# A change to a kernel

A Trainium2 kernel in raw Bass. Each change is traced through the code before it is run; then its result is given, and at the end why.

## The inputs

From the reference program:

~~~python
kernel_name = 'mk_perceiver_d2_seqx_r4_5978d6'
~~~

The reference program's inputs, by name, type and shape:

~~~text
x: float32 [2, 256, 256]
ctx_1024: float32 [2, 4096, 256]
fside_1x1xSxS2_0: float32 [1, 1, 256, 4096]
L0_xattn_Wq: float32 [256, 512]
L0_xattn_Wk: float32 [256, 512]
L0_xattn_Wv: float32 [256, 512]
L0_xattn_Wo: float32 [512, 256]
L0_xattn_bo: float32 [256]
L0_attn_Wq: float32 [256, 256]
L0_attn_Wk: float32 [256, 256]
L0_attn_Wv: float32 [256, 256]
L0_attn_Wb: float32 [256, 4]
L0_attn_Wgamma: float32 [256, 4]
L0_attn_rot_logit: float32 [4]
L0_attn_conv_q: float32 [256, 4]
L0_attn_conv_k: float32 [256, 4]
L0_attn_conv_v: float32 [256, 4]
L0_attn_o_norm_w: float32 [64]
L0_attn_Wo: float32 [256, 256]
L0_attn_frac_conv_w: float32 [4, 256, 2]
L0_attn_frac_gate_w: float32 [256, 1]
L0_attn_frac_gate_b: float32 [1]
L0_attn_mixer_norm_w: float32 [256]
L0_ffn_router_W: float32 [256, 15]
L0_ffn_router_b: float32 [15]
L0_ffn_sW1: float32 [256, 256]
L0_ffn_sb1: float32 [256]
L0_ffn_sW2: float32 [256, 256]
L0_ffn_sb2: float32 [256]
L0_ffn_eW1: float32 [15, 256, 256]
L0_ffn_eb1: float32 [15, 256]
L0_ffn_eW2: float32 [15, 256, 256]
L0_ffn_eb2: float32 [15, 256]
L1_xattn_Wq: float32 [1024, 256]
L1_xattn_Wk: float32 [1024, 256]
L1_xattn_Wv: float32 [1024, 256]
L1_xattn_Wp: float32 [256, 1024]
L1_attn_wq: float32 [256, 256]
L1_attn_bq: float32 [256]
L1_attn_wk: float32 [256, 256]
L1_attn_bk: float32 [256]
L1_attn_wv: float32 [256, 256]
L1_attn_bv: float32 [256]
L1_attn_wo: float32 [256, 256]
L1_attn_bo: float32 [256]
L1_ffn_wf: float32 [256, 256]
L1_ffn_uf: float32 [256, 256]
L1_ffn_bf: float32 [256]
L1_ffn_wi: float32 [256, 256]
L1_ffn_ui: float32 [256, 256]
L1_ffn_bi: float32 [256]
L1_ffn_wc: float32 [256, 256]
L1_ffn_uc: float32 [256, 256]
L1_ffn_bc: float32 [256]
L1_ffn_wo: float32 [256, 256]
L1_ffn_uo: float32 [256, 256]
L1_ffn_bo: float32 [256]
L1_ffn_in_c: float32 [256]
~~~

## The kernel

This version passes the check below. Parts that the changes do not touch are left out, as marked.

~~~python
from contextlib import ExitStack
import numpy as np
import concourse.bass as bass
from concourse import mybir
F32 = mybir.dt.float32
F32R = mybir.dt.float32r
I32 = mybir.dt.int32
ALU = mybir.AluOpType
ACT = mybir.ActivationFunctionType
AX = mybir.AxisListType
P = 128
FREE = 1
B, S, D, S2 = 2, 256, 256, 4096
T = B * S // P
DC = D // P
LN_EPS = 1e-5
class Core:
    def __init__(self, nc, stack):
        self.nc, self.stack = nc, stack
        self.ps = stack.enter_context(nc.psum_tensor("ps", [P, 8, 512], F32))
        self.X = self.sb("X", [P, T, D])
        self.XN = self.sb("XN", [P, T, D])
        self.XNT = self.sb("XNT", [P, DC, T * P])
        self.ident = self.sb("ident", [P, P])
        self.ones = self.sb("ones", [P, P])
        self.eps = self.sb("eps", [P, 1])
# ... lines 27 to 34 left out
    def sb(self, name, shape, dtype=F32):
        return self.stack.enter_context(self.nc.sbuf_tensor(name, shape, dtype))
    def sem(self, name):
        return self.stack.enter_context(self.nc.semaphore(name))
def start(nc, c, x_in):
    x_loaded, cleared = c.sem("x_loaded"), c.sem("ident_cleared")
    with nc.Block() as block:
# ... lines 42 to 46 left out
        def _(dve):
            dve.memset(c.ones[:, :], 1.0)
            dve.memset(c.eps[:, :], LN_EPS)
# ... lines 50 to 61 left out
def norm_scalar(c, act, k):
    act.wait_ge(c.ln_var, T * (k + 1))
    act.activation(c.deviation[:, :], c.moments[:, :, 1], ACT.Sqrt, bias=c.eps[:, 0:1]).then_inc(c.ln_std, 1)
def norm_vector_rows(c, dve, k):
# ... lines 66 to 68 left out
    for t in range(T):
        dve.tensor_scalar(c.XN[:, t, :], c.X[:, t, :], c.moments[:, t, 0:1], c.inverse[:, t:t + 1],
                          ALU.subtract, ALU.mult).then_inc(c.ln_rows, 1)
    dve.wait_ge(c.ln_turned, k + 1)
    dve.tensor_copy(c.XNT[:, :, :], c.ps[:, 0:DC, :]).then_inc(c.ln_ready, 1)
# ... lines 74 to 79 left out
def cross_attention(nc, c, k, tag, wqkv, w_out, b_out, ctx_t, bias, heads, scale):
    PAIRS, HD = heads // 2, 64
    START = c.iterations
    END = START + B * PAIRS
    c.iterations, batches_before = END, c.batches
    c.batches += B
    KC = 1024
    NKC = S2 // KC
# ... lines 88 to 90 left out
    NSC = 2 * NKC
    BY_ACT = (1, 3)
    EK = (2, 4, 4, 6, 7)
    EV = (2, 4, 6, 7)
    AHEAD = 3
    with ExitStack() as stack:
        def sb(name, shape, dtype=F32):
            return stack.enter_context(nc.sbuf_tensor(f"{tag}_{name}", shape, dtype))
        def sem(name):
            if name not in c.attention:
# ... lines 101 to 109 stand in the diff
        PH = sb("turned_hi", [P, 4, 2, S], F32R)
        PL = sb("turned_lo", [P, 4, 2, S], F32R)
        OT = sb("heads_out", [P, 2, S])
        BIAS = sb("bias", [P, 2, S2]) if bias is not None else None
        bo = sb("b_out", [1, D])
        top = sb("top", [P, 2, NKC])
        ntop = sb("ntop", [P, 2])
        part = sb("part", [P, 2, 2, NKC])
        total = sb("total", [P, 2, 2])
        share = sb("share", [P, 2, 2])
        turnstile = sb("turnstile", [P, NSC])
# ... lines 121 to 126 stand in the diff
        scores_kept, top_done, exp_done = sem("scores_kept"), sem("top_done"), sem("exp_done")
        total_done, share_done = sem("total_done"), sem("share_done")
        turned, turned_high, turned_low = sem("turned"), sem("turned_high"), sem("turned_low")
        weighed, o_kept = sem("weighed"), sem("o_kept")
        projected, x_added = sem("projected"), sem("x_added")
        b_done, b_added = sem("b_done"), sem("b_added")
        FREE_PLACES, FREE_BANKS = 4, AHEAD
        order = ([("keys", 0), ("keys", 1), ("queries", 0), ("keys", 2), ("keys", 3)] +
                 [("scores A", i) for i in range(NSC)] +
                 [("values", 0), ("values", 1), ("projected", 0), ("values", 2), ("values", 3)] +
                 [("scores B", i) for i in range(NSC)])
        def slot(kind, i=0):
            u = 2 * (order.index((kind, i)) % 2)
            return c.ps[:, u:u + 2, :].rearrange("p a n -> p (a n)")
        SCORES = ("scores A", "scores B")
        def row(m):
            return m // PAIRS - START // PAIRS
        def projection(head):
            return slot("projected")[:, 0:512] if head else slot("queries")[:, 512:1024]
        with nc.Block() as block:
            @block.sync
            def _(sync):
                def load_weights(m, pair):
                    sync.dma_start(W[:, :, :, :], wqkv[bass.ds(pair, 1), :, :, :, :].rearrange(
                        "o p a j n -> p (o a) j n")).then_inc(weights_in, 16)
                def load_w_out(m, pair):
                    sync.wait_ge(x_added, 4 * m + FREE)
                    sync.dma_start(WO[:, :, :], w_out[bass.ds(pair, 1), :, :, :].rearrange(
                        "o p a n -> p (o a) n")).then_inc(w_out_in, 16)
                for b in range(B):
                    m = START + b * PAIRS
# ... lines 158 to 160 left out
                    for j in range(NKC):
                        sync.dma_start(CT[:, :, j * KC:(j + 1) * KC],
                                       ctx_t[b, :, j * KC:(j + 1) * KC].rearrange("(i p) n -> p i n", p=P)
# ... lines 164 to 168 left out
                    with sync.Fori(1, PAIRS) as pair:
                        m = START + b * PAIRS + pair
                        sync.wait_ge(values_kept, NKC * m)
                        load_weights(m, pair)
                        load_w_out(m, pair)
            @block.gpsimd
            def _(pool):
                if START == 0:
                    pool.engine_nop().then_inc(weighed, FREE_PLACES)
# ... lines 178 to 183 stand in the diff
                    at = order.index((kind, i)) - 2
                    if first and at < 0:
                        return
                    what, n = order[at]
                    back = m if at >= 0 else m - 1
                    if what == "keys":
                        pe.wait_ge(keys_kept, NKC * back + n + 1)
# ... lines 191 to 197 stand in the diff
                        else:
                            pe.wait_ge(x_added, 4 * back + FREE)
                    else:
                        pe.wait_ge(scores_kept, 2 * NSC * back + NSC * SCORES.index(what) + n + 1)
                def keys(m, j, first=False):
                    take("keys", j, m, first)
                    if j == 0:
                        pe.wait_ge(weights_in, 16 * m + 16)
# ... lines 206 to 222 stand in the diff
                    pe.wait_ge(w_out_in, 16 * m + 16)
                    for qt in range(2):
                        last = pe.matmul(projection(head)[:, qt * D:(qt + 1) * D], OT[:, head, qt * P:(qt + 1) * P],
                                         WO[:, head, :], start=True, stop=True)
                    last.then_inc(projected, 1)
                def values(m, j, first=False):
                    take("values", j, m, first)
# ... lines 230 to 236 stand in the diff
                    take(SCORES[head], i, m)
                    chunk, qt = divmod(i, 2)
# ... lines 239 to 245 stand in the diff
                            last = pe.matmul(slot(SCORES[head], i)[:, h * 512:(h + 1) * 512],
                                             QS[:, half, head, qt * P:(qt + 1) * P], KS[:, head, at:at + 512],
                                             start=(half == 0), stop=(half == 1))
                    last.then_inc(scores_done, 1)
                def turn(m, head, g):
                    before = g - AHEAD if g >= AHEAD else max(n - NG for n in range(NG) if n % AHEAD == g)
                    pe.wait_ge(turned_low, 2 * NG * m + NG * head + before + 1 + FREE_BANKS)
                    if g % GC == 0:
                        pe.wait_ge(exp_done, 2 * NSC * m + NSC * head + 2 * (g // GC) + 2)
                    for kt in range(2):
                        for qt in range(2):
                            at = (2 * g + kt) * P
                            last = pe.transpose(c.ps[:, 4 + g % AHEAD, kt * S + qt * P:kt * S + (qt + 1) * P],
                                                E[:, qt, at:at + P], c.ident[:, :])
                    last.then_inc(turned, 1)
                def weigh(m, head, g):
# ... lines 262 to 267 left out
                    for kt in range(2):
                        for n, part_of in enumerate((PH, PL)):
                            last = pe.matmul(c.ps[:, 7, head * S:(head + 1) * S],
                                             VS[:, 2 * g + kt, head, :, :].rearrange("p a d -> p (a d)"),
                                             part_of[:, t % 4, kt, :], start=(g == 0 and kt == 0 and n == 0),
# ... lines 273 to 286 left out
                if b_out is not None:
                    pe.wait_ge(rest_in, 16)
                    pe.matmul(c.ps[:, 7, 0:D], c.ones[0:1, 0:P], bo[0:1, :], start=True, stop=True).then_inc(b_done, 1)
                for kind, j in order[:NKC + 1]:
                    if kind == "keys":
                        keys(START, j, first=True)
                    else:
                        queries(START, first=True)
                for i in range(NSC):
                    scores(START, 0, i)
                values(START, 0, first=True)
                values(START, 1, first=True)
                start_attending(START, 0)
                values(START, 2, first=True)
                values(START, 3, first=True)
                if b_out is not None:
                    pe.wait_ge(b_added, T)
                with pe.Fori(START, END - 1) as m:
                    attend(m, 0, lambda i: scores(m, 1, i))
                    keys(m + 1, 0)
                    keys(m + 1, 1)
                    start_attending(m, 1)
                    queries(m + 1)
                    project(m, 0)
                    keys(m + 1, 2)
                    keys(m + 1, 3)
# ... lines 313 to 320 left out
                m = END - 1
# ... lines 322 to 328 left out
            def _(act):
                def keys_hi(m, j):
                    act.wait_ge(keys_done, NKC * m + j + 1)
                    act.activation(KS[0:HD, 0, j * KC:(j + 1) * KC], slot("keys", j)[0:HD, :],
                                   ACT.Copy).then_inc(keys_high, 1)
                    if j in BY_ACT:
                        act.activation(KS[0:HD, 1, j * KC:(j + 1) * KC], slot("keys", j)[HD:P, :],
                                       ACT.Copy).then_inc(keys_high, 1)
                def values_hi(m, j):
                    act.wait_ge(values_done, NKC * m + j + 1)
                    act.activation(VS[:, j * (KC // P):(j + 1) * (KC // P), :, 0, :],
                                   slot("values", j).rearrange("p (n h d) -> p n h d", h=2, d=HD),
# ... lines 341 to 348 stand in the diff
                        act.wait_ge(top_done, 2 * m + head + 1)
                    at = E[:, qt, chunk * KC:(chunk + 1) * KC]
                    act.activation(at, at, ACT.Exp, bias=ntop[:, qt:qt + 1],
                                   accum_out=part[:, head, qt, chunk:chunk + 1]).then_inc(exp_done, 1)
                def turned_hi(m, head, g):
                    t = NG * head + g
                    act.wait_ge(turned, 2 * NG * m + t + 1)
                    act.wait_ge(weighed, 2 * NG * m + t + FREE_PLACES - 3)
                    act.activation(PH[:, t % 4, :, :].rearrange("p a n -> p (a n)"), c.ps[:, 4 + g % AHEAD, :],
                                   ACT.Copy).then_inc(turned_high, 1)
                def output(m, head):
                    act.wait_ge(weighed, 2 * NG * m + NG * (head + 1) + FREE_PLACES)
                    act.activation(OT[:, head, :], c.ps[:, 7, head * S:(head + 1) * S], ACT.Copy).then_inc(o_kept, 1)
# ... lines 362 to 383 left out
                for kind, j in order[:NKC + 1]:
                    if kind == "keys":
                        keys_hi(START, j)
                    else:
                        queries_hi(START)
                exponentials_and_values(START)
                with act.Fori(START, END - 1) as m:
# ... lines 391 to 407 left out
                m = END - 1
# ... lines 409 to 414 left out
            def _(dve):
                def keys_lo(m, j):
                    at = slice(j * KC, (j + 1) * KC)
                    src = slot("keys", j)
                    if j not in BY_ACT:
                        dve.wait_ge(keys_done, NKC * m + j + 1)
                        dve.tensor_copy(KS[0:HD, 1, at], src[HD:P, :]).then_inc(keys_high_b, 1)
                    act_parts = (NKC + len(BY_ACT)) * m + j + sum(n < j for n in BY_ACT)
                    dve.wait_ge(keys_high, act_parts + 1)
                    dve.tensor_tensor(KS[HD:P, 0, at], src[0:HD, :], KS[0:HD, 0, at].bitcast(F32), ALU.subtract)
                    if j in BY_ACT:
                        dve.wait_ge(keys_high, act_parts + 2)
                    else:
                        dve.wait_ge(keys_high_b, (NKC - len(BY_ACT)) * m + j + 1 - sum(n < j for n in BY_ACT))
                    dve.tensor_tensor(KS[HD:P, 1, at], src[HD:P, :], KS[0:HD, 1, at].bitcast(F32),
                                      ALU.subtract).then_inc(keys_kept, 1)
                def values_lo(m, j):
                    kts = slice(j * (KC // P), (j + 1) * (KC // P))
                    dve.wait_ge(values_high, NKC * m + j + 1)
                    dve.tensor_tensor(VS[:, kts, :, 1, :],
                                      slot("values", j).rearrange("p (n h d) -> p n h d", h=2, d=HD),
# ... lines 436 to 445 stand in the diff
                    at = E[:, qt, chunk * KC:(chunk + 1) * KC]
                    peak = top[:, qt, chunk:chunk + 1]
                    if bias is None:
                        ins = dve.tensor_scalar(at, slot(SCORES[head], i), 1.0, None, ALU.mult, ALU.max, accum_out=peak)
                    else:
                        dve.memset(turnstile[:, i:i + 1], 0.0)
                        ins = dve.tensor_tensor_reduce(at, slot(SCORES[head], i), BIAS[:, qt, chunk * KC:(chunk + 1) * KC],
                                                       1.0, -3.0e38, ALU.add, ALU.max, peak)
                    ins.then_inc(scores_kept, 1)
# ... lines 455 to 457 left out
                def turned_lo(m, head, g):
                    t = NG * head + g
                    dve.wait_ge(turned_high, 2 * NG * m + t + 1)
                    dve.tensor_tensor(PL[:, t % 4, :, :].rearrange("p a n -> p (a n)"), c.ps[:, 4 + g % AHEAD, :],
                                      PH[:, t % 4, :, :].rearrange("p a n -> p (a n)").bitcast(F32),
                                      ALU.subtract).then_inc(turned_low, 1)
# ... lines 464 to 468 left out
                def add(m, head):
# ... lines 470 to 474 left out
                    for qt in range(2):
                        tokens = c.X[:, bass.ds(row(m) * 2 + qt, 1), :].rearrange("p o n -> p (o n)")
# ... lines 477 to 493 left out
                for kind, j in order[:NKC + 1]:
                    if kind == "keys":
                        keys_lo(START, j)
                    else:
                        queries_lo(START)
                for i in range(NSC):
                    scores_out(START, 0, i)
                maxima(START, 0)
# ... lines 502 to 505 left out
                values_lo(START, 0)
                values_lo(START, 1)
                low_parts(START, 0, range(AHEAD))
                values_lo(START, 2)
                values_lo(START, 3)
                with dve.Fori(START, END - 1) as m:
# ... lines 512 to 530 left out
                m = END - 1
# ... lines 532 to 541 left out
        self.eng, self.sem, self.n = eng, sem, 0
# ... lines 543 to 550 left out
CH = 32
def chunk_masks():
    r = np.arange(P)
    same = (r[:, None] // CH) == (r[None, :] // CH)
# ... lines 555 to 558 left out
    masks = [-(same & upper).astype(np.float32), (same & ~lower).astype(np.float32),
             -pairs(1).astype(np.float32), pairs(1).T.astype(np.float32)]
    masks += [pairs(m).astype(np.float32) for m in (2, 4, 8, 16)]
    return np.ascontiguousarray(np.stack(masks, 1))
def chunk_rows():
    r = np.arange(P)
    return (r[:, None, None] // CH == np.arange(P // CH)[None, :, None]).astype(np.float32) / CH
def angles():
    inv = (1.0 / 10000.0 ** (np.arange(0, 64, 2, dtype=np.float32) / np.float32(64))).astype(np.float32)
    ang = np.arange(S, dtype=np.float32)[:, None] * inv[None, :]
    both = np.stack([np.sin(ang), np.cos(ang)]).reshape(2, 2, P, 32)
    both = np.broadcast_to(both.transpose(2, 0, 1, 3)[:, :, None, :, None, :], (P, 2, B, 2, 4, 32))
    return np.ascontiguousarray(both.reshape(P, 2, T * 4, 32).astype(np.float32))
def delta_rule(nc, c, k, a):
    H, HD, M = 4, 64, T * 4
    NCH = S // CH
    with ExitStack() as stack:
        def sb(name, shape):
            return stack.enter_context(nc.sbuf_tensor(f"delta_{name}", shape, F32))
        def sem(name):
            return c.sem(f"delta_{name}")
        W = sb("w", [P, 3, DC, D])
# ... lines 581 to 590 left out
        ONW = sb("o_norm", [P, HD])
# ... lines 592 to 600 left out
        Q = sb("q", [P, M, HD])
        K = sb("k", [P, M, HD])
        KB = sb("kb", [P, M, HD])
        U = sb("u", [P, M, HD])
        R = sb("rotated", [P, M, HD])
        R2 = sb("rotated2", [P, M, HD])
# ... lines 607 to 609 left out
        CT = sb("channels_first", [P, 3, DC, T * P])
# ... lines 611 to 616 left out
        ST = sb("state", [P, 2 * B, HD])
        SG = sb("state_decayed", [P, 2 * B, HD])
        O = sb("o", [P, M, HD])
# ... lines 620 to 644 left out
        def heads(v, n=HD):
            return v.rearrange("p (m d) -> p m d", d=n)
        def lane(h):
            return slice((h % 2) * HD, (h % 2) * HD + HD)
# ... lines 649 to 654 left out
        def step_at(n, b, h):
            at = (n % 2) * 2 * B * HD + (2 * b + h // 2) * HD
            return slice(at, at + HD)
        def step_of(bank, row, n, b):
            at = (n % 2) * 2 * B * HD + 2 * b * HD
            return c.ps[row, bank:bank + 2, at:at + 2 * HD].rearrange("p a (u d) -> p u a d", d=HD)
        def by_parity(v):
            return v.rearrange("p (u a) d -> p u a d", a=2)
        with nc.Block() as block:
            @block.sync
            def _(sync):
                for i, (to, what) in enumerate([
                    (W[:, :, :, :], a["delta_w"]), (CW[:, :, :, :], a["delta_conv"]), (W9[:, :, :], a["delta_w9"]),
# ... lines 668 to 677 left out
            def _(pe):
# ... lines 679 to 681 left out
                for s in range(3):
                    for j in range(DC):
                        for i in range(DC):
                            last = pe.matmul(c.ps[:, 2 + 2 * s + j, :], W[:, s, i, j * P:(j + 1) * P],
                                             c.XNT[:, i, :], start=(i == 0), stop=(i == DC - 1))
                    last.then_inc(lin_done, 1)
                for t in range(T):
                    for i in range(DC):
                        last = pe.matmul(c.ps[:, 0, t * 16:t * 16 + 9], c.XNT[:, i, t * P:(t + 1) * P],
# ... lines 691 to 693 left out
                pe.matmul(c.ps[:, 1, 0:M * 4], c.ones[:, :], GM[:, :, :, :].rearrange("p t c h -> p (t c h)"),
# ... lines 695 to 719 left out
                for t in range(T):
                    tok = slice(t * P, (t + 1) * P)
                    for kind, (left, right) in enumerate([(1, 2), (2, 1), (1, 0)]):
                        if t >= 1:
                            pe.wait_ge(grams_kept, 3 * (t - 1) + kind + 1)
                        for h in range(H):
                            last = pe.matmul(gram(kind, t, h),
                                             CT[lane(h), left, h // 2, tok], CT[lane(h), right, h // 2, tok],
# ... lines 728 to 757 left out
                for m in range(M):
                    last = pe.matmul(bank2(2)[:, m * HD:(m + 1) * HD], XT[:, m, :], U[:, m, :],
# ... lines 760 to 767 left out
                for n in range(NCH):
                    row = slice(n % 4 * CH, n % 4 * CH + CH)
# ... lines 770 to 776 left out
                    if n >= 1:
# ... lines 778 to 780 left out
                        for b, h in chains:
                            last = pe.matmul(c.ps[row, 2 + h % 2, step_at(n, b, h)], WT[lane(h), h // 2, tok(b)],
# ... lines 783 to 786 left out
                    if n >= 1:
                        for b, h in chains:
                            pe.matmul(c.ps[row, 4 + h % 2, step_at(n, b, h)], CT[lane(h), 0, h // 2, tok(b)],
                                      state(b, h), start=(b == 0 and h < 2), stop=False, skip_group_check=True)
                        pe.wait_ge(ut_done, B * n)
                    for b, h in chains:
                        at = (b * H + h) * HD
                        last = pe.matmul(c.ps[lane(h), 6 + n % 2, (2 * b + h // 2) * HD:(2 * b + h // 2 + 1) * HD],
                                         K[row, tile(b) * H + h, :], U[row, tile(b) * H + h, :],
                                         start=True, stop=True)
                    last.then_inc(ku_done, 1)
                    for b, h in chains:
                        m = tile(b) * H + h
                        last = pe.matmul(c.ps[row, 4 + h % 2, step_at(n, b, h)], AQ[row, m, row], U[row, m, :],
# ... lines 801 to 817 left out
            def _(act):
# ... lines 819 to 831 left out
                for m in range(M):
                    act.activation(U[:, m, :], bank2(6)[:, m * HD:(m + 1) * HD], ACT.Copy,
                                   scale=G9[:, m // H, m % H:m % H + 1]).then_inc(v_ready, 1)
# ... lines 835 to 837 left out
                for s in range(3):
                    act.wait_ge(turned, s + 1)
                    act.activation(CT[:, s, :, :], c.ps[:, 2 + 2 * s:4 + 2 * s, :], ACT.Copy).then_inc(turned_kept, 1)
# ... lines 841 to 845 left out
                act.activation(FRS[:, :, 1], FRS[:, :, 0], ACT.Sqrt, scale=1.0 / D, bias=c.eps[:, 0:1]).then_inc(frac_root, 1)
                act.wait_ge(uw_done, 1)
                act.activation(U[:, :, :].rearrange("p m d -> p (m d)"), bank2(2), ACT.Copy).then_inc(uw_kept, 1)
                act.wait_ge(uw_done, 2)
                act.activation(WT[:, :, :], c.ps[:, 4:6, :], ACT.Copy, scale=-1.0).then_inc(uw_kept, 1)
                for n in range(NCH):
                    row = slice(n % 4 * CH, n % 4 * CH + CH)
                    act.wait_ge(o_done, n + 1)
                    for b in range(B):
                        m = (2 * b + n // 4) * H
                        act.activation(by_parity(O[row, m:m + H, :]), step_of(4, row, n, b), ACT.Copy).then_inc(o_kept, 1)
                act.wait_ge(o_sums, 1)
                act.activation(NS[:, 0, :], NQ[:, 0, :], ACT.Sqrt, scale=1.0 / HD, bias=c.eps[:, 0:1]).then_inc(o_roots, 1)
                act.wait_ge(o_turned, 1)
                act.activation(OT[:, :, :], c.ps[:, 0:DC, :], ACT.Copy).then_inc(o_turned_kept, 1)
            @block.gpsimd
            def _(pool):
# ... lines 863 to 868 left out
                for j in range(DC):
                    st.add(pool.tensor_scalar(F[:, j, :], c.XNT[:, j, :], FS[:, j:j + 1], None, ALU.mult))
                for i in range(4):
                    d = 2 ** i
                    for j in range(DC):
                        x = c.XNT[:, j, :].rearrange("p (b n) -> p b n", b=B)
                        term = FT[:, j, :].rearrange("p (b n) -> p b n", b=B)
                        st.add(pool.tensor_scalar(term[:, :, d:], x[:, :, :S - d], FW[:, j, i, 0:1], None, ALU.mult))
# ... lines 877 to 887 left out
            def _(dve):
# ... lines 889 to 892 left out
                for s in range(3):
                    dve.wait_ge(lin_done, s + 1)
                    for i in range(4):
                        for j in range(DC):
# ... lines 897 to 901 left out
                            else:
                                ins = dve.scalar_tensor_tensor(out=y[:, :, i:], in0=lin[:, :, :S - i], scalar=w,
# ... lines 904 to 910 left out
                for t in range(T):
                    dve.tensor_tensor(GM[:, t, :, :], ROWS[:, :, :].to_broadcast([P, P // CH, H]),
                                      G9[:, t, 4:8].unsqueeze(1).to_broadcast([P, P // CH, H]),
# ... lines 914 to 916 left out
                for kind in range(2):
                    for t in range(T):
                        st.add(dve.tensor_tensor(MANG[:, kind, t * H:(t + 1) * H, :], ANG[:, kind, t * H:(t + 1) * H, :],
                                                 MIX[:, :].unsqueeze(2).to_broadcast([P, H, 32]), ALU.mult))
                st.after()
                dve.wait_ge(gamma_mean, 1)
                for par in range(2):
                    half = slice(par * HD, par * HD + HD)
                    mean = c.ps[half, 1, 0:M * 4].rearrange("p (tc h) -> p tc h", h=H)
                    dve.tensor_copy(GS[half, :, :, :].rearrange("p t c h -> p (t c) h"),
                                    mean[:, :, par::2]).then_inc(gates_done, 1)
                for s, out in enumerate([Q, K]):
# ... lines 929 to 937 left out
                    for t in range(T):
                        st.add(dve.tensor_tensor(out[:, t * H:(t + 1) * H, :], src[:, t * H:(t + 1) * H, :],
                                                 KEEP[:, :].unsqueeze(2).to_broadcast([P, H, HD]), ALU.mult))
                    st.after()
                    st.add(dve.tensor_tensor(R[:, :, 0:32], R[:, :, 0:32], R2[:, :, 0:32], ALU.subtract))
# ... lines 943 to 950 left out
                    ins = dve.tensor_tensor(out[:, :, :], out[:, :, :],
                                            NI[:, s, :].unsqueeze(2).to_broadcast([P, M, HD]), ALU.mult)
# ... lines 953 to 957 left out
                for t in range(T):
                    ins = dve.tensor_tensor(KB[:, t * H:(t + 1) * H, :], K[:, t * H:(t + 1) * H, :],
                                            G9[:, t, 0:4].unsqueeze(2).to_broadcast([P, H, HD]), ALU.mult)
                ins.then_inc(k_ready, 1)
                def mask(n):
                    return MASK[:, n, :].unsqueeze(1).to_broadcast([P, H, P])
                eye = c.ident[:, :].unsqueeze(1).to_broadcast([P, H, P])
# ... lines 965 to 1004 left out
                for n in range(NCH):
                    row = slice(n % 4 * CH, n % 4 * CH + CH)
                    if n >= 1:
                        dve.wait_ge(ws_done, n)
                        for b in range(B):
                            m = (2 * b + n // 4) * H
                            u = by_parity(U[row, m:m + H, :])
                            dve.tensor_tensor(u, u, step_of(2, row, n, b), ALU.add).then_inc(ut_done, 1)
                    ku = c.ps[:, 6 + n % 2, 0:2 * B * HD].rearrange("p (m d) -> p m d", d=HD)
# ... lines 1014 to 1018 left out
                    if n + 1 < NCH:
                        dve.wait_ge(state_done, n + 1)
                        for b in range(B):
                            g = GS[:, 2 * b + (n + 1) // 4, (n + 1) % 4, :]
                            st.add(dve.tensor_tensor(SG[:, 2 * b:2 * b + 2, :], ST[:, 2 * b:2 * b + 2, :],
                                                     g.unsqueeze(2).to_broadcast([P, 2, HD]), ALU.mult))
# ... lines 1025 to 1030 left out
                st.alone(dve.tensor_tensor(O[:, :, :], O[:, :, :], NI[:, 0, :].unsqueeze(2).to_broadcast([P, M, HD]),
                                           ALU.mult))
                dve.tensor_tensor(O[:, :, :], O[:, :, :], ONW[:, :].unsqueeze(1).to_broadcast([P, M, HD]),
# ... lines 1034 to 1038 left out
def before():
    n = 15
    return np.ascontiguousarray(np.broadcast_to(np.tril(np.ones((n, n), np.float32), -1), (P, n, n)))
def experts(nc, c, k, a):
    N, TOP = 15, 3
    E = N + 1
    with ExitStack() as stack:
        def sb(name, shape):
            return stack.enter_context(nc.sbuf_tensor(f"moe_{name}", shape, F32))
        def sem(name):
            return c.sem(f"moe_{name}")
# ... lines 1050 to 1055 left out
        TRI = sb("before", [P, N, N])
# ... lines 1057 to 1062 left out
        CW = sb("weights", [P, T, E])
# ... lines 1064 to 1070 left out
        with nc.Block() as block:
            @block.sync
            def _(sync):
                with sync.Fori(0, E // 2) as i:
                    for s in range(2):
                        sync.wait_ge(y_done[s], FREE + i)
                        sync.dma_start(W1[:, s, :, :], a["moe_w1"][bass.ds(i * 2 + s, 1), :, :, :].rearrange(
                            "o p j n -> p (o j) n")).then_inc(weights_in[s], 16)
                        sync.dma_start(W2[:, s, :, :], a["moe_w2"][bass.ds(i * 2 + s, 1), :, :, :].rearrange(
                            "o p j n -> p (o j) n")).then_inc(weights_in[s], 16)
            @block.scalar
            def _(act):
# ... lines 1083 to 1091 left out
                with act.Fori(0, E // 2) as i:
                    for s in range(2):
                        act.wait_ge(hidden, i * 2 + s + 1)
                        for j in range(DC):
                            act.activation(HT[:, s, j, :], c.ps[:, 2 * s + j, :], ACT.Relu,
                                           bias=B1[:, bass.ds(i * 2 + s, 1), j]).then_inc(relu, 1)
            @block.tensor
            def _(pe):
# ... lines 1100 to 1102 left out
                for t in range(T):
                    for i in range(DC):
                        pe.matmul(c.ps[:, 2, t * 16:t * 16 + N], c.XNT[:, i, t * P:(t + 1) * P], RW[:, i, :],
                                  start=(i == 0), stop=False)
                    last = pe.matmul(c.ps[:, 2, t * 16:t * 16 + N], c.ones[0:1, 0:P], RB[:, :], start=False, stop=True)
# ... lines 1108 to 1116 left out
                with pe.Fori(0, E // 2) as i:
                    def first(s):
                        pe.wait_ge(weights_in[s], i * 32 + 32)
                        pe.wait_ge(relu, FREE + i * 4)
                        for j in range(DC):
                            for m in range(DC):
                                last = pe.matmul(c.ps[:, 2 * s + j, :], W1[:, s, m, j * P:(j + 1) * P],
                                                 c.XNT[:, m, :], start=(m == 0), stop=(m == DC - 1))
# ... lines 1125 to 1144 left out
            def _(dve):
# ... lines 1146 to 1153 left out
                st.alone(dve.tensor_tensor(PR[:, :, :], PR[:, :, :], SM[:, :].unsqueeze(2).to_broadcast([P, T, N]),
                                           ALU.mult))
                one = PR[:, :, :].unsqueeze(3).to_broadcast([P, T, N, N])
                other = PR[:, :, :].unsqueeze(2).to_broadcast([P, T, N, N])
                tri = TRI[:, :, :].unsqueeze(1).to_broadcast([P, T, N, N])
# ... lines 1159 to 1172 left out
                with dve.Fori(0, E // 2) as i:
                    for s in range(2):
                        dve.wait_ge(y_done[s], FREE + i + 1)
                        dve.wait_ge(added, i * (2 * T) + T + s * T)
                        for t in range(T):
                            dve.scalar_tensor_tensor(out=c.X[:, t, :],
                                                     in0=c.ps[:, 4 + 2 * s + t // 2, t % 2 * D:(t % 2 + 1) * D],
                                                     scalar=CW[:, t, bass.ds(i * 2 + s, 1)], in1=c.X[:, t, :],
# ... lines 1181 to 1184 left out
def head_lanes():
    return np.ascontiguousarray((np.arange(P)[:, None] // 16 == np.arange(8)[None, :]).astype(np.float32))
def quantised_attention(nc, c, k, a):
# ... lines 1188 to 1190 left out
    with ExitStack() as stack:
        def sb(name, shape, dt=F32):
            return stack.enter_context(nc.sbuf_tensor(f"quant_{name}", shape, dt))
        def sem(name):
            return c.sem(f"quant_{name}")
        W = sb("w", [P, 4, DC, D])
# ... lines 1197 to 1218 left out
        PRD = sb("products", [P, 4, DC, S])
# ... lines 1220 to 1241 left out
        with nc.Block() as block:
            @block.sync
            def _(sync):
                for i, n in enumerate(names):
                    sync.dma_start(W[:, i, :, :], a[f"L1_attn_w{n}"].rearrange("(j p) n -> p j n", p=P)).then_inc(loads, 16)
# ... lines 1247 to 1252 left out
            def _(act):
                norm_scalar(c, act, k)
                for n in range(4):
                    act.wait_ge(w_turned, n + 1)
                    act.activation(WIT[:, n, :, :].rearrange("p i n -> p (i n)"), psb[:, (2 + n) * 1024:(2 + n) * 1024 + 512],
                                   ACT.Copy).then_inc(w_kept, 1)
                act.wait_ge(v_turned, 1)
                act.activation(VT[:, :, :].rearrange("p t n -> p (t n)"), psb[:, 2 * 1024:3 * 1024], ACT.Copy).then_inc(v_kept, 1)
                act.wait_ge(a_turned, 1)
                act.activation(AIT[:, :, :].rearrange("p j n -> p (j n)"), psb[:, 4 * 1024:5 * 1024], ACT.Copy).then_inc(a_kept, 1)
            @block.tensor
            def _(pe):
                calls = [0]
                def gather(n):
# ... lines 1267 to 1271 left out
                    pe.matmul(c.ps[:, 0, 0:n], c.ones[0:n, 0:P], DG[0:n, 0:n], start=True, stop=True).then_inc(spread, 1)
# ... lines 1273 to 1329 left out
            def _(dve):
# ... lines 1331 to 1344 left out
                def quantise(out, src, factor, n, shape):
                    tmp = TMP[:, 0:shape]
                    do(dve.tensor_scalar(tmp, src, factor, ROUND, ALU.mult, ALU.add))
                    return dve.tensor_scalar(out, tmp, ROUND, float(n), ALU.subtract, ALU.min)
                def whole(x, y, r, up=False):
                    do(dve.tensor_scalar(y, x, BIG, None, ALU.min))
                    st.add(dve.tensor_tensor(x, x, y, ALU.subtract))
                    do(dve.tensor_scalar(r, y, BIG, BIG, ALU.add, ALU.subtract))
                    do(dve.tensor_tensor(y, r, y, ALU.is_lt if up else ALU.is_gt))
                    do(dve.tensor_tensor(r, r, y, ALU.add if up else ALU.subtract))
# ... lines 1355 to 1358 left out
                column(0, c.XNT[:, :, :].rearrange("p j n -> p (j n)")).then_inc(col, 1)
                dve.wait_ge(loads, 16 * 6)
                do(dve.tensor_reduce(WM[:, :, :], W[:, :, :, :], AX.X, ALU.max, apply_absolute_value=True))
# ... lines 1362 to 1367 left out
                quantise(XI[:, :, :].rearrange("p j n -> p (j n)"), c.XNT[:, :, :].rearrange("p j n -> p (j n)"),
                         inv_x, 127, DC * T * P).then_inc(x_int, 1)
                for n in range(4):
                    dve.wait_ge(x_int, 1)
                    for j in range(DC):
                        st.add(dve.tensor_scalar(TMP[:, (n * DC + j) * D:(n * DC + j + 1) * D], W[:, n, j, :],
                                                 WV[:, n, j:j + 1], ROUND, ALU.mult, ALU.add))
                    st.after()
                    dve.tensor_scalar(WI[:, n, :, :].rearrange("p j n -> p (j n)"), TMP[:, n * DC * D:(n + 1) * DC * D],
                                      ROUND, 127.0, ALU.subtract, ALU.min).then_inc(w_ready, 1)
                def biases(lo, hi, scale):
                    do(dve.tensor_scalar(BS[:, lo:hi, :], WS[:, lo:hi, :], scale, None, ALU.mult))
# ... lines 1380 to 1382 left out
                    do(dve.tensor_tensor(BT[:, lo:hi, :], BT[:, lo:hi, :], BI[:, lo:hi, :], ALU.subtract))
                    do(dve.tensor_scalar(BI[:, lo:hi, :], BI[:, lo:hi, :], ROUND, ROUND, ALU.add, ALU.subtract))
# ... lines 1385 to 1404 left out
                for t in range(2):
                    for s in range(2):
                        dve.tensor_tensor(PRD[:, 2 * t + s, :, :], QI[:, 0, :, t * S:(t + 1) * S],
                                          QI[:, 1, :, s * S:(s + 1) * S], ALU.mult).then_inc(products, 1)
# ... lines 1409 to 1430 left out
                for s_ in range(2):
                    st.add(dve.tensor_tensor(A[:, s_::2, :], A[:, s_::2, :], RM[:, :, :], ALU.subtract))
# ... lines 1433 to 1438 left out
                do(dve.tensor_scalar(y1, z2, ROUND, ROUND, ALU.add, ALU.subtract))
                do(dve.tensor_tensor(y2, y1, z2, ALU.is_gt))
                do(dve.tensor_tensor(y1, y1, y2, ALU.subtract))
# ... lines 1442 to 1469 left out
                for t in range(2):
                    for s_ in range(2):
                        for u in range(2):
                            p_ = Z[:, 2 * t + s_, u * HW:(u + 1) * HW].unsqueeze(2).to_broadcast([P, HW, HW])
# ... lines 1474 to 1499 left out
def recurrent(nc, c, k, a):
    FG, IG, CG, OG = range(4)
    with ExitStack() as stack:
        def sb(name, shape):
            return stack.enter_context(nc.sbuf_tensor(f"cell_{name}", shape, F32))
        def sem(name):
            return c.sem(f"cell_{name}")
        W = sb("w", [P, 4, DC, D])
        U = sb("u", [P, 4, DC, D])
        BV = sb("b", [P, 5, DC])
        C = sb("state", [P, DC, S])
        F = sb("gates", [P, 3, DC, S])
        TM = sb("kept", [P, DC, S])
        H = sb("out", [P, DC, T * P])
# ... lines 1514 to 1518 left out
        with nc.Block() as block:
            @block.sync
            def _(sync):
                sync.dma_start(W[:, :, :, :], a["cell_w"]).then_inc(loads, 16)
# ... lines 1523 to 1525 left out
            def _(pe):
# ... lines 1527 to 1529 left out
                for gate in (FG, IG, CG):
                    for j in range(DC):
                        for i in range(DC):
                            pe.matmul(c.ps[:, bank(gate, j), :], W[:, gate, i, j * P:(j + 1) * P], c.XNT[:, i, :],
                                      start=(i == 0), stop=False, skip_group_check=True)
                def recur(t):
                    pe.wait_ge(state, t + 1)
                    for gate in (FG, IG, CG):
                        for j in range(DC):
                            for i in range(DC):
                                last = pe.matmul(c.ps[:, bank(gate, j), t * S:(t + 1) * S],
# ... lines 1541 to 1544 left out
                for j in range(DC):
                    for i in range(DC):
                        pe.matmul(c.ps[:, bank(OG, j), :], W[:, OG, i, j * P:(j + 1) * P], c.XNT[:, i, :],
# ... lines 1548 to 1550 left out
                for j in range(DC):
                    for t in range(B):
                        for i in range(DC):
                            last = pe.matmul(c.ps[:, bank(OG, j), t * S:(t + 1) * S],
# ... lines 1555 to 1563 left out
            def _(act):
                norm_scalar(c, act, k)
                act.wait_ge(loads, 16 * 3)
                for t in range(B):
                    for n, gate in enumerate((FG, IG, CG)):
                        act.wait_ge(sums, 3 * t + n + 1)
                        for j in range(DC):
                            act.activation(F[:, gate, j, :], c.ps[:, bank(gate, j), t * S:(t + 1) * S],
# ... lines 1572 to 1578 left out
            def _(dve):
# ... lines 1580 to 1582 left out
                dve.tensor_copy(C[:, :, :], BV[:, 4, :].unsqueeze(2).to_broadcast([P, DC, S])).then_inc(state, 1)
# ... lines 1584 to 1602 left out
def build(nc, a, out, stages=range(6)):
    with ExitStack() as stack:
        c = Core(nc, stack)
        start(nc, c, a["x"])
        run = [
            lambda k: cross_attention(nc, c, k, "plain", a["wqkv0"], a["w_out0"], a["L0_xattn_bo"],
                                      a["ctx_t"], None, 8, 64 ** -0.5),
            lambda k: delta_rule(nc, c, k, a),
            lambda k: experts(nc, c, k, a),
            lambda k: cross_attention(nc, c, k, "biased", a["wqkv1"], a["w_out1"], None, a["ctx_t"],
                                      a["fside"], 16, D ** -0.5),
            lambda k: quantised_attention(nc, c, k, a),
            lambda k: recurrent(nc, c, k, a),
        ]
        for k, stage in enumerate(stages):
# ... lines 1618 to 1627 stand in the diff
def layout(i):
    a = {k: np.ascontiguousarray(v) for k, v in i.items()}
    a["wqkv0"] = by_pair(a.pop("L0_xattn_Wq"), a.pop("L0_xattn_Wk"), a.pop("L0_xattn_Wv"))
    a["wqkv1"] = by_pair(a.pop("L1_xattn_Wq").T, a.pop("L1_xattn_Wk").T, a.pop("L1_xattn_Wv").T)
    a["w_out0"], a["w_out1"] = heads_twice(a.pop("L0_xattn_Wo")), heads_twice(a.pop("L1_xattn_Wp").T)
    a["ctx_t"] = np.ascontiguousarray(a.pop("ctx_1024").transpose(0, 2, 1))
    a["fside"] = a.pop("fside_1x1xSxS2_0")[0, 0]
    rows = lambda m: np.asarray(m).reshape(DC, P, -1).transpose(1, 0, 2)
    a["delta_w"] = np.ascontiguousarray(np.stack([rows(a.pop(f"L0_attn_W{n}")) for n in "qkv"], 1))
    a["delta_conv"] = np.ascontiguousarray(np.stack([rows(a.pop(f"L0_attn_conv_{n}")) for n in "qkv"], 1))
    a["delta_w9"] = np.ascontiguousarray(np.concatenate(
        [rows(a.pop("L0_attn_Wb")), rows(a.pop("L0_attn_Wgamma")), rows(a.pop("L0_attn_frac_gate_w"))], 2))
    a["delta_frac"] = np.ascontiguousarray(a.pop("L0_attn_frac_conv_w").reshape(4, DC, P, 2).transpose(2, 1, 0, 3))
    a["delta_angles"], a["delta_masks"], a["delta_rows"] = angles(), chunk_masks(), chunk_rows()
    w1 = np.concatenate([a.pop("L0_ffn_eW1"), a.pop("L0_ffn_sW1")[None]])
    w2 = np.concatenate([a.pop("L0_ffn_eW2"), a.pop("L0_ffn_sW2")[None]])
    a["moe_w1"], a["moe_w2"] = (np.ascontiguousarray(w.reshape(-1, DC, P, D).transpose(0, 2, 1, 3)) for w in (w1, w2))
    b1 = np.concatenate([a.pop("L0_ffn_eb1"), a.pop("L0_ffn_sb1")[None]])
    a["moe_b1"] = np.ascontiguousarray(b1.reshape(-1, DC, P).transpose(2, 0, 1))
    a["moe_b2"] = np.concatenate([a.pop("L0_ffn_eb2"), a.pop("L0_ffn_sb2")[None]])
    a["moe_router"], a["moe_before"] = np.ascontiguousarray(rows(a.pop("L0_ffn_router_W"))), before()
    a["quant_b"] = np.ascontiguousarray(np.stack([a.pop(f"L1_attn_b{n}").reshape(DC, P).T for n in "qkvo"], 1))
    a["quant_lanes"] = head_lanes()
    a["cell_w"] = np.ascontiguousarray(np.stack([rows(a.pop(f"L1_ffn_w{n}").T) for n in "fico"], 1))
    a["cell_u"] = np.ascontiguousarray(np.stack([rows(a.pop(f"L1_ffn_u{n}").T) for n in "fico"], 1))
    a["cell_b"] = np.ascontiguousarray(np.stack(
        [a.pop(f"L1_ffn_{n}").reshape(DC, P).T for n in ("bf", "bi", "bc", "bo", "in_c")], 1))
    return a
def kernel(**inputs):
# ... lines 1657 to 1662 left out
    out = nc.dram_tensor("out_x", (B, S, D), F32, kind="ExternalOutput").ap()
# ... lines 1664 to 1666 left out
~~~

## The check

Each version is built for the chip and then run in the instruction-level simulator with its race detector on. The run must end, and the outputs must be finite and agree with the reference within bounds. A version can fail by a data race, a semaphore race, a deadlock, NaN or inf, wrong values, a read of memory that it has not written, or a refusal by the build. The simulator fills memory that was never written with NaN and refuses most reads of bytes that still belong to an earlier tile.

## Change 1, to the kernel above

~~~diff
--- before.py
+++ after.py
@@ -101,9 +101,10 @@
                 c.attention[name] = c.sem(f"cross_{name}")
             return c.attention[name]
         CT = sb("context", [P, DC, S2])
-        W = sb("weights", [P, 4, DC, P])
+        W = sb("weights", [P, 3, DC, P])
         WO = sb("w_out", [P, 2, D])
         QS = sb("queries", [P, 2, 2, S], F32R)
+        QP = sb("pair_queries", [P, 2, S], F32R)
         KS = sb("keys", [P, 2, S2], F32R)
         VS = sb("values", [P, KT, 2, 2, HD], F32R)
         E = sb("scores", [P, 2, S2])
@@ -121,6 +122,7 @@
         context_in = [sem(f"context_in_{j}") for j in range(NKC)]
         weights_in, w_out_in, rest_in = sem("weights_in"), sem("w_out_in"), c.sem(f"{tag}_rest_in")
         keys_done, values_done, scores_done = sem("keys_done"), sem("values_done"), sem("scores_done")
+        q_low = sem("q_low")
         q_done, q_high, q_kept = sem("q_done"), sem("q_high"), sem("q_kept")
         keys_high, keys_high_b, keys_kept = sem("keys_high"), sem("keys_high_b"), sem("keys_kept")
         values_high, values_kept = sem("values_high"), sem("values_kept")
@@ -178,6 +180,18 @@
                     pool.engine_nop().then_inc(turned_low, FREE_BANKS)
                     pool.engine_nop().then_inc(x_added, FREE)
                     pool.engine_nop().then_inc(o_kept, FREE)
+                def spread_queries(m):
+                    pool.wait_ge(q_low, m + 1)
+                    for n in range(4):
+                        if n > 0:
+                            pool.wait_ge(q_kept, 4 * m + n)
+                        head, half = divmod(n, 2)
+                        ones = c.ones[head * HD:(head + 1) * HD, 0:1].to_broadcast([HD, 2, S])
+                        part_of = QP[head * HD:(head + 1) * HD, :, :].bitcast(F32)
+                        pool.tensor_tensor(QS[half * HD:(half + 1) * HD, :, head, :], part_of, ones,
+                                           ALU.mult).then_inc(q_kept, 1)
+                with pool.Fori(START, END) as m:
+                    spread_queries(m)
             @block.tensor
             def _(pe):
                 def take(kind, i, m, first=False):
@@ -191,7 +205,7 @@
                     elif what == "values":
                         pe.wait_ge(values_kept, NKC * back + n + 1)
                     elif what == "queries":
-                        pe.wait_ge(q_kept, back + 1)
+                        pe.wait_ge(q_low, back + 1)
                     elif what == "projected":
                         if first:
                             pe.wait_ge(values_kept, NKC * m + 1)
@@ -206,17 +220,15 @@
                     pe.wait_ge(context_in[j], 16 * (batches_before + row(m)) + 16)
                     for h in range(2):
                         for i in range(DC):
-                            last = pe.matmul(slot("keys", j)[:, h * 512:(h + 1) * 512], W[:, 2, i, :],
+                            last = pe.matmul(slot("keys", j)[:, h * 512:(h + 1) * 512], W[:, 1, i, :],
                                              CT[:, i, j * KC + h * 512:j * KC + (h + 1) * 512],
                                              start=(i == 0), stop=(i == DC - 1))
                     last.then_inc(keys_done, 1)
                 def queries(m, first=False):
                     take("queries", 0, m, first)
-                    for head in range(2):
-                        for i in range(DC):
-                            last = pe.matmul(slot("queries")[:, head * S:(head + 1) * S], W[:, head, i, :],
-                                             c.XNT[:, i, bass.ds(row(m) * S, S)],
-                                             start=(i == 0), stop=(i == DC - 1))
+                    for i in range(DC):
+                        last = pe.matmul(slot("queries")[:, 0:S], W[:, 0, i, :],
+                                         c.XNT[:, i, bass.ds(row(m) * S, S)], start=(i == 0), stop=(i == DC - 1))
                     last.then_inc(q_done, 1)
                 def project(m, head):
                     pe.wait_ge(o_kept, 2 * m + head + 1 + FREE)
@@ -230,7 +242,7 @@
                     for n in range(KC // P):
                         for i in range(DC):
                             last = pe.matmul(slot("values", j)[:, n * P:(n + 1) * P],
-                                             CT[:, i, j * KC + n * P:j * KC + (n + 1) * P], W[:, 3, i, :],
+                                             CT[:, i, j * KC + n * P:j * KC + (n + 1) * P], W[:, 2, i, :],
                                              start=(i == 0), stop=(i == DC - 1))
                     last.then_inc(values_done, 1)
                 def scores(m, head, i):
@@ -239,7 +251,7 @@
                     if head == 0:
                         pe.wait_ge(keys_kept, NKC * m + chunk + 1)
                         if i == 0:
-                            pe.wait_ge(q_kept, m + 1)
+                            pe.wait_ge(q_kept, 4 * m + 4)
                     for h in range(2):
                         at = chunk * KC + h * 512
                         for half in range(2):
@@ -341,8 +353,7 @@
                                    ACT.Copy).then_inc(values_high, 1)
                 def queries_hi(m):
                     act.wait_ge(q_done, m + 1)
-                    act.activation(QS[:, 0, :, :].rearrange("p h n -> p (h n)"), slot("queries")[:, 0:512], ACT.Copy,
-                                   scale=scale).then_inc(q_high, 1)
+                    act.activation(QP[:, 0, :], slot("queries")[:, 0:S], ACT.Copy, scale=scale).then_inc(q_high, 1)
                 def exponential(m, head, i):
                     chunk, qt = divmod(i, 2)
                     if i == 0:
@@ -436,10 +447,9 @@
                                       VS[:, kts, :, 0, :].bitcast(F32), ALU.subtract).then_inc(values_kept, 1)
                 def queries_lo(m):
                     dve.wait_ge(q_high, m + 1)
-                    dve.scalar_tensor_tensor(out=QS[:, 1, :, :].rearrange("p h n -> p (h n)"), in0=slot("queries")[:, 0:512],
-                                             scalar=scale,
-                                             in1=QS[:, 0, :, :].rearrange("p h n -> p (h n)").bitcast(F32),
-                                             op0=ALU.mult, op1=ALU.subtract).then_inc(q_kept, 1)
+                    dve.scalar_tensor_tensor(out=QP[:, 1, :], in0=slot("queries")[:, 0:S], scalar=scale,
+                                             in1=QP[:, 0, :].bitcast(F32), op0=ALU.mult,
+                                             op1=ALU.subtract).then_inc(q_low, 1)
                 def scores_out(m, head, i):
                     chunk, qt = divmod(i, 2)
                     dve.wait_ge(scores_done, 2 * NSC * m + NSC * head + i + 1)
@@ -1618,10 +1628,8 @@
             run[stage](k)
         finish(nc, c, out)
 def by_pair(wq, wk, wv):
-    q = np.repeat(wq.reshape(D, -1, 2, 1, P // 2), 2, 3)
-    q1, q2 = (q[:, :, h].reshape(D, -1) for h in range(2))
-    w = np.stack([q1, q2, wk, wv])
-    return np.ascontiguousarray(w.reshape(4, DC, P, -1, P).transpose(3, 2, 0, 1, 4))
+    w = np.stack([wq, wk, wv]).reshape(3, DC, P, -1, P)
+    return np.ascontiguousarray(w.transpose(3, 2, 0, 1, 4))
 def heads_twice(w):
     w = np.repeat(w.reshape(-1, 2, 1, P // 2, D), 2, 2)
     return np.ascontiguousarray(w.reshape(-1, 2, P, D).transpose(0, 2, 1, 3))
~~~

### Trace

1. Hunks in order.
- Buffers: `W` goes from [P,4,DC,P] to [P,3,DC,P], and `QP` [P,2,S] F32R is new.
- Semaphores: `q_low` is new.
- GpSimd gains `spread_queries` in a `Fori(START, END)`, which reads `QP` and `c.ones`, writes `QS`, and increments `q_kept` four times per m.
- `take` waits `q_low` for the query slot.
- `keys` uses weight 1, `queries` uses weight 0 with one 128-column product, and `values` uses weight 2.
- `scores` waits `q_kept >= 4*m + 4`.
- `queries_hi` writes `QP[:, 0, :]`; `queries_lo` writes `QP[:, 1, :]` and increments `q_low`.
- `by_pair` stacks three matrices.

2. Host layout. The old `q1` held head 0's 64 columns twice per pair and `q2` held head 1's twice. The new `wq` keeps its natural order, so a pair's 128 columns are head 0 then head 1. `reshape(3, DC, P, -1, P)` and `transpose(3, 2, 0, 1, 4)` give [pair, p, 3, DC, 128]. The DMA pattern `"o p a j n -> p (o a) j n"` with a = 3 fits `W`. Readers use 0 for q, 1 for k and 2 for v, matching `np.stack([wq, wk, wv])`. Is any index 3 left? `keys`, `queries` and `values` are all changed, and no printed line reads another.

3. Query product. `W[:, 0, i, :]` is 128 by 128, the moving operand is 256 columns, and the output is `slot("queries")[:, 0:S]`. That is 1024 bytes in bank 0, since order index 2 gives u = 0. Two matmuls, start at i = 0 and stop at i = 1, form one group in the bank. Partitions 0-63 hold head 0 and 64-127 hold head 1. `projection(1)` lies in columns 512:1024, which is bank 1, so it is untouched.

4. Do the values arrive in `QS` as before? Trip n = 0: head 0, half 0 writes `QS[0:64, :, 0, :]` from `QP[0:64]`. n = 1 writes `QS[64:128, :, 0, :]` from `QP[0:64]`. n = 2 writes `QS[0:64, :, 1, :]` from `QP[64:128]`. n = 3 writes `QS[64:128, :, 1, :]` from `QP[64:128]`. Dimension 1 is high/low on both sides. All 128 partitions of both parts of both heads are covered, so no NaN remains. `KS` has the high part in 0:64 and low in 64:128; the two-step sum over `half` therefore still forms (q_hi + q_lo)(k_hi + k_lo). Multiplication by 1.0 leaves already rounded values unchanged, and the output is F32R as before.

5. Reads of `QP` by GpSimd. ACT increments `q_high` on writing the high part. DVE waits `q_high >= m + 1` and then writes the low part with `q_low`. GpSimd waits `q_low >= m + 1`. Both writes are ordered before the read. `c.ones` comes from the `start` block's `dve.memset(c.ones[:, :], 1.0)`, in an earlier block.

6. May ACT overwrite `QP` for m + 1 while GpSimd still reads m? `queries_hi(m + 1)` waits `q_done >= m + 2`. PE issues `queries(m + 1)` after `attend(m, 0, ...)`, and before that it passed `scores(m, 0, 0)`, which waited `q_kept >= 4*m + 4`. For m = 0 that is 4, all four copies complete. The chain closes for DVE's write too, since it follows `q_high`.

7. May GpSimd overwrite `QS` while PE reads it? The writes for m + 1 need `q_low >= m + 2`, thus `q_done >= m + 2`. In the loop, `scores(m, 1, i)` is passed to `attend(m, 0, ...)`, before `queries(m + 1)`. The Trainium skill's TensorE page says matmuls start and complete in program order, so the increment on the last query matmul covers those reads.

8. `q_kept` values. GpSimd is now its only incrementer. For m = 0: waits 1, 2, 3 before n = 1, 2, 3. For m = 7: 29, 30, 31, ending at 32. The second call reuses the named semaphores, START = 8 and END = 24: its first m waits 33, 34, 35 and ends at 36 = 4*8 + 4; the last m = 23 ends at 96. Between n = 3 of m and n = 0 of m + 1 there is the chain through PE's wait, so increments cannot be confused. `q_low` rises once per m, and all pairs run through `queries_lo`, whose calls are in unchanged places.

9. Slot release. Keys 3 at index 4 follows the query at index 2. `pe.wait_ge(q_low, back + 1)` comes after DVE's read, and DVE's read came after ACT's. GpSimd reads no PSUM, so `q_kept` is not needed there. `back` is m for index 2, giving `q_low >= m + 1`, which is met by the queries already issued.

10. Could the new loop deadlock? GpSimd issues the initial credits for `weighed`, `turned_low`, `x_added` and `o_kept` before the loop. `spread_queries` waits only for `q_low` and its own increments. `scores(m, 0, 0)` waits on it after `queries(m)`, in an order with no cycle.

11. Operand legality. No PSUM operand appears on GpSimd. Both inputs start at partition `head * HD`; the output starts at `half * HD`, so n = 1 and n = 2 shift by 64 partitions. The skill's GPSIMD page describes native partitions per core but states no rule refusing such starts. The cross-core read warning concerns data written by the preceding Pool instruction; here the inputs come from ACT and DVE and are waited for. `to_broadcast([HD, 2, S])` is applied to a rank-2 slice [64, 1], while the printed uses keep ranks equal. Whether the builder accepts added dimensions cannot be settled from the code, so this stays a risk of refusal. The DVE operation has one PSUM and one SBUF tensor input, which is legal.

12. Space, biased call, bytes per partition. `CT`, `KS`, `VS`, `E` and `BIAS` take 5*32768 = 163840. `W` 3072, `WO` 2048, `QS` 4096, `QP` 2048 bring 175104. `PH` and `PL` add 16384, `OT` 2048, `bo` 1024: 194560. Small ones add 168. The printed `Core` buffers add 12288 + 1024 + 4 = 13316. The total is 208044 against about 212992, leaving 4948 for the unseen `Core` statistics; growth is 1024. The known names there (`moments` 32, `deviation` and `inverse` 16 each) are small, although lines 27 to 34 are not shown.

13. Weights reload. `load_weights` still waits `values_kept >= NKC*m`, after all products of the previous pair; 16 per DMA is unchanged.

14. Weighing. Values, ordering, counts and space close. The riskiest new access is GpSimd's rewrite of `QS` against PE's `scores(m, 1, i)`; `pool.wait_ge(q_low, m + 1)` closes it through `q_done`. The open risks are refusals of the rank-raising broadcast or the partition shift on GpSimd. The forecast is a pass.

Verdict before the run: it passes the check (chance of passing: 74 in 100).

### Result

The version passed the check.

## Why change 1 passed

A near version failed with a data race:

~~~text
RaceCondition: Serialization hazard (Pool instruction with Q7 core 4 writing SBUF partitions 64-79 then Pool instruction with Q7 core 0 writing SBUF partitions 64-79): the earlier instruction is Pool instruction #13 and engine Pool is only synchronized with Pool instructions through #7 when the current instruction issues; two Q7 cores both reading, or both writing, the same 16 SBUF partitions at the same time can corrupt data and hang the Pool engine (seen on trn2 hardware). Make the Pool engine wait for the earlier instruction's completion before it issues the current one.
Earlier instruction:
[cut]
~~~

From that version to this one:

~~~diff
--- before.py
+++ after.py
@@ -120,5 +120,4 @@
         share = sb("share", [P, 2, 2])
         turnstile = sb("turnstile", [P, NSC])
-        pool_turnstile = sb("pool_turnstile", [P, 1])
         context_in = [sem(f"context_in_{j}") for j in range(NKC)]
         weights_in, w_out_in, rest_in = sem("weights_in"), sem("w_out_in"), c.sem(f"{tag}_rest_in")
@@ -184,10 +183,12 @@
                 def spread_queries(m):
                     pool.wait_ge(q_low, m + 1)
-                    pool.tensor_tensor(pool_turnstile[:, :], c.eps[:, :], c.eps[:, :], ALU.add)
-                    for head in range(2):
-                        for half in range(2):
-                            last = pool.tensor_copy(QS[half * HD:(half + 1) * HD, :, head, :],
-                                                    QP[head * HD:(head + 1) * HD, :, :])
-                    last.then_inc(q_kept, 1)
+                    for n in range(4):
+                        if n > 0:
+                            pool.wait_ge(q_kept, 4 * m + n)
+                        head, half = divmod(n, 2)
+                        ones = c.ones[head * HD:(head + 1) * HD, 0:1].to_broadcast([HD, 2, S])
+                        part_of = QP[head * HD:(head + 1) * HD, :, :].bitcast(F32)
+                        pool.tensor_tensor(QS[half * HD:(half + 1) * HD, :, head, :], part_of, ones,
+                                           ALU.mult).then_inc(q_kept, 1)
                 with pool.Fori(START, END) as m:
                     spread_queries(m)
@@ -251,5 +252,5 @@
                         pe.wait_ge(keys_kept, NKC * m + chunk + 1)
                         if i == 0:
-                            pe.wait_ge(q_kept, m + 1)
+                            pe.wait_ge(q_kept, 4 * m + 4)
                     for h in range(2):
                         at = chunk * KC + h * 512
~~~

The fragile place is the added `pool.tensor_tensor` in `spread_queries`: two Q7 cores may write the same 16 partitions when one Pool instruction follows another unwaited. The message states that rule. Cores are counted from the operand's start partition.

The near version first wrote `pool_turnstile[:, :]`, all 128 partitions, so core 4 wrote 64-79. Its copies into `QS[half * HD:(half + 1) * HD, :, head, :]` with half 1 start at 64, so core 0 writes 64-79. No wait stood between them. The turnstile is the likely earlier instruction: it is the only printed one in that function wide enough to use core 4. The bytes differ, and the partitions alone matter.

The passing version drops the turnstile. Every Pool operand there has 64 partitions starting at 0 or 64, so only cores 0-3 work, and core 0 touches just 0-15 and 64-79. In addition `pool.wait_ge(q_kept, 4 * m + n)` makes each instruction wait for the previous one's completion; before n = 0, `pool.wait_ge(q_low, m + 1)` does so, for every pair after the first, through PE's `pe.wait_ge(q_kept, 4 * m + 4)` of the pair before. Whether the narrow form without the waits passes is not run.

That same wait on `q_low` keeps `QS` from being rewritten under PE, through `q_done`.

On a chip. No chip run of this version is shown, and a pass in the simulator leaves that open.

The trace in hindsight. The forecast was right. Steps 5 to 8 decided it: the `q_low`, `q_done` and `q_kept` chains hold as counted, 4 for m = 0, 36 for m = 8 and 96 for m = 23.

Step 3 is false: "`projection(1)` lies in columns 512:1024, which is bank 1". That is `projection(0)`; `projection(1)` is `slot("projected")[:, 0:512]`, index 15 in `order`, bank 2.

Step 11 treated only reads across cores and never asked which cores write 64-79, so the near version's fault went unexamined.

The pass settles the broadcast from [64, 1], the 64-partition shift in the build, and space, whose printed sum of 208044 is right. Steps 6, 7, 8 and 10 lean on left-out loop lines and the body of `attend`; step 12 guessed the sizes of unseen buffers.

To carry over. When Pool compute instructions of differing width or start partition are added, count each operand's cores from its own start and require a completion wait wherever two cores meet on the same 16 partitions, even in different buffers.
